# A change to a kernel

A Trainium2 kernel in raw Bass. Each change is traced through the code before it is run; then its result is given, and at the end why.

## The inputs

The reference program's inputs, by name, type and shape:

~~~text
L0_attn_hidden_states: float32 [1, 2048, 1024]
L0_attn_wq: float32 [1024, 1024]
L0_attn_bq: float32 [1024]
L0_attn_wk: float32 [1024, 1024]
L0_attn_bk: float32 [1024]
L0_attn_wv: float32 [1024, 1024]
L0_attn_bv: float32 [1024]
L0_attn_wl: float32 [1024, 1024]
L0_attn_bl: float32 [1024]
L0_ffn_w1: float32 [2752, 1024]
L0_ffn_w2: float32 [2752, 1024]
L0_ffn_w3: float32 [1024, 2752]
~~~

## The kernel

This version passes the check below. Parts that the changes do not touch are left out, as marked.

~~~python
from contextlib import ExitStack
import numpy as np
import concourse.bass as bass
from concourse import mybir
F32 = mybir.dt.float32
F16 = mybir.dt.float16
I32 = mybir.dt.int32
I8 = mybir.dt.int8
ALU = mybir.AluOpType
ACT = mybir.ActivationFunctionType
AX = mybir.AxisListType
ALL_MAX = bass.bass_isa.ReduceOp.max
P = 128
QUAD = 32
BANK = 512
EPS = 1e-5
X_SCALE = 2.0 ** 10
TINY = 2.0 ** -60
EXPONENT_BITS = 0x7F800000
BLOCK = 64
# ... lines 21 to 27 left out
def strict_compare(bound):
# ... lines 29 to 31 left out
    for k in range(2000):
        scale = np.float32(1.0 + k * 2.0 ** -23)
        bias = np.float32(np.float64(scale) * middle)
        off = abs(np.float64(bias) / np.float64(scale) - middle)
        if best is None or off < best[0]:
            best = (off, float(scale), -float(bias))
    return best[1], best[2]
COMPARE = [strict_compare(b) for b in BOUNDS]
# ... lines 40 to 44 left out
SUMMED = [k for k in range(LEVELS) if k != APART]
# ... lines 46 to 53 left out
class Count:
# ... lines 55 to 61 left out
    def wait(self, eng):
        eng.wait_ge(self.sem, self.base + self.off)
def layer(nc, x, wq, bq, wk, bk, wv, bv, w1, w2, w3, out):
    TOK, E = x.shape[-2:]
    FF = w1.shape[0]
    HD = QUAD
    HEADS = E // HD
    C = E // P
    T = TOK // P
    SB = TOK // BANK
    ST_BLOCK = BANK // P
    FT = FF // P
    REST = FF - FT * P
    NB = E // BLOCK
    HALVES = E // BANK
    GROUP = 2
    x_dram = x.rearrange("a s e -> (a s) e")
    x1_dram = nc.dram_tensor("x1", [TOK, E], F32).ap()
    x2_hi_dram = nc.dram_tensor("x2_hi_dram", [TOK, E], F16).ap()
    x2_lo_dram = nc.dram_tensor("x2_lo_dram", [TOK, E], F16).ap()
    with ExitStack() as whole:
# ... lines 83 to 108 left out
        attend_sync, attend_gpsimd, attend_vector, attend_scalar, attend_tensor, ff_raw, x1_out, x2_out, projected = attention(nc, locals())
        feed_sync, feed_gpsimd, feed_vector, feed_scalar, feed_tensor = feed_forward(nc, locals())
        def both(attend_program, feed_program, eng):
            feed = feed_program(eng)
            attend_program(eng, feed)
# ... lines 114 to 131 left out
def attention(nc, g):
    C, T, E, NB, FT, REST, HEADS, HD, ST_BLOCK = (g[k] for k in "C T E NB FT REST HEADS HD ST_BLOCK".split())
# ... lines 134 to 144 left out
    with ExitStack() as mine:
        def sb(name, shape, dt=F32):
            return mine.enter_context(nc.sbuf_tensor(name, shape, dt))
        wT_hi = sb("wT_hi", [P, 3, C, E], F16)
        wT_lo = sb("wT_lo", [P, 3, C, E], F16)
# ... lines 150 to 152 left out
        with nc.sbuf_tensor("w_raw0", [P, C, E], F32) as w_raw0:
            pass
        bias = sb("bias", [P, 3, E])
        x_nat = sb("x_nat", [P, 2, E])
        xT_hi = sb("xT_hi", [P, 2, C, P], F16)
        xT_lo = sb("xT_lo", [P, 2, C, P], F16)
# ... lines 159 to 177 left out
        x_turned = sem("x_turned")
        x_hi_done = sem("x_hi_done")
        x_lo_done = sem("x_lo_done")
        held = sem("held")
        def load_x(sp, n, slot):
# ... lines 183 to 189 stand in the diff
            seq.wait(dve)
# ... lines 191 to 197 stand in the diff
        def inv_std(pool, n):
            pool.wait_ge(var_ready, n + 1)
            nc.gpsimd.tensor_tensor(rstd[:], var_eps[:], power[:, 0:1], ALU.pow).then_inc(rstd_ready, 1)
        def norm_apply(dve, n, slot):
            dve.wait_ge(rstd_ready, n + 1)
            nc.vector.tensor_scalar(x_nat[:, slot], x_nat[:, slot], mean_var[:, 0:1], rstd[:, 0:1],
                                    ALU.subtract, ALU.mult).then_inc(normed, 1)
        def turn(rows, done):
            for h in range(2):
                for c in range(4 * h, 4 * h + 4):
                    last = nc.tensor.transpose(bank[:, TURN + h, (c % 4) * P:(c % 4 + 1) * P], rows[:, c * P:(c + 1) * P], ident[:])
                last.then_inc(done, 1)
        def split_hi(act, n, hi, turned, hi_done):
            for h in range(2):
                act.wait_ge(turned, 2 * n + h + 1)
                nc.scalar.activation(hi[:, 4 * h:4 * h + 4].rearrange("p c s -> p (c s)"), bank[:, TURN + h],
                                     ACT.Copy, scale=X_SCALE).then_inc(hi_done, 1)
        def split_lo(dve, n, lo, hi, hi_done, lo_done):
            for h in range(2):
                dve.wait_ge(hi_done, 2 * n + h + 1)
                nc.vector.scalar_tensor_tensor(lo[:, 4 * h:4 * h + 4].rearrange("p c s -> p (c s)"), bank[:, TURN + h], X_SCALE,
                                               hi[:, 4 * h:4 * h + 4].rearrange("p c s -> p (c s)"),
                                               ALU.mult, ALU.subtract).then_inc(lo_done, 1)
        RING = 4
        FILLS = C * 2
        PART = C // LOADS
# ... lines 224 to 226 left out
        with (nc.sbuf_tensor("w_raw1", [P, C, E], F32) as w_raw1, nc.sbuf_tensor("w_raw2", [P, C, E], F32) as w_raw2,
              nc.sbuf_tensor("part_max", [P, 3, LOADS], F32) as part_max,
              nc.sbuf_tensor("lo_abs", [P, E], F16) as lo_abs, nc.Block() as block):
            w_raw = [w_raw0, w_raw1, w_raw2]
            @block.sync
            def _(sp):
                for m in range(3):
                    rows = w_qkv[m].rearrange("(t p) d -> p t d", p=P)
                    for k in range(LOADS):
                        part = slice(k * PART, (k + 1) * PART)
                        sp.dma_start(w_raw[m][:, part], rows[:, part]).then_inc(w_in[m][k], 16)
# ... lines 238 to 240 left out
                for m in range(3):
                    sp.dma_start(bias[:, m], b_qkv[m].rearrange("(o n) -> o n", o=1).to_broadcast([P, E])).then_inc(bias_in, 16)
# ... lines 243 to 263 left out
            def _(dve):
# ... lines 265 to 271 left out
                def find_scale(m):
# ... lines 273 to 280 left out
                    seq.mark(nc.vector.tensor_scalar(un_scale[:, col], pow2[:, col], 2.0 ** -14 / X_SCALE, None, ALU.mult))
                    seq.wait(dve)
                    nc.vector.tensor_scalar(w_scale[:, col], inv_pow2[:, col], 2.0 ** 14, None, ALU.mult).then_inc(scale_set, 1)
# ... lines 284 to 286 left out
                for m in range(3):
                    dve.wait_ge(scale_set, m + 1)
                    for f in range(FILLS):
# ... lines 290 to 293 left out
                        nc.vector.scalar_tensor_tensor(wT_lo[dst], bank[:, n % RING], w_scale[:, m:m + 1], wT_hi[dst],
                                                       ALU.mult, ALU.subtract).then_inc(w_lo_done, 1)
# ... lines 296 to 303 left out
                split_lo(dve, 0, xT_lo[:, 0], xT_hi[:, 0], x_hi_done, x_lo_done)
# ... lines 305 to 307 left out
            def _(act):
# ... lines 309 to 314 left out
                for m in range(3):
                    act.wait_ge(scale_set, m + 1)
                    for f in range(FILLS):
# ... lines 318 to 320 left out
                        nc.scalar.activation(wT_hi[:, m, c, half * BANK:half * BANK + BANK], bank[:, n % RING],
                                             ACT.Copy, scale=w_scale[:, m:m + 1]).then_inc(w_hi_done, 1)
                        if half == 1 and n > 1:
                            look_at_lo(n // 2 - 1)
                split_hi(act, 0, xT_hi[:, 0], x_turned, x_hi_done)
                look_at_lo(3 * C - 1)
            @block.tensor
            def _(pe):
# ... lines 329 to 341 left out
                        last.then_inc(w_turned, 1)
                pe.wait_ge(normed, 1)
                turn(x_nat[:, 0], x_turned)
        qkv = sb("qkv", [P, 2, E])
# ... lines 346 to 351 stand in the diff
        p_diag = sb("p_diag", [P, QUAD, P])
        probs = sb("probs", [P, QUAD, HEADS])
        flipped = sb("flipped", [P, E])
        ff_raw = sb("ff_raw", [P, 2, E])
        stats2 = sb("stats2", [P, 2, 6])
        mean_var2 = sb("mean_var2", [P, 2])
        var_eps2 = sb("var_eps2", [P, 1])
# ... lines 359 to 376 left out
        var2_ready = sem("var2_ready")
        rstd2_ready = sem("rstd2_ready")
        normed2 = sem("normed2")
        x2_turned = sem("x2_turned")
        x2_hi_done = sem("x2_hi_done")
        x2_lo_done = sem("x2_lo_done")
        x2_out = sem("x2_out")
# ... lines 384 to 392 left out
        def all_steps(eng, step, tail, feed):
            first_steps(step)
            middle_steps(eng, step, feed)
            tail(feed)
        def first_steps(step):
            step(0, 0, None, attend=False, end=False)
            step(1, 1, None, end=False)
        def middle_steps(eng, step, feed):
            with eng.Fori(0, LOOP) as it:
# ... lines 402 to 404 left out
            step(T - 1, 1, None, normalize=False, feed=feed)
        IN_LOOP = (5, 4)
        assert FT == 2 + 3 * LOOP + 1 and REST
        def looks(n, u, it):
            if it is not None:
                places = [u * IN_LOOP[0] + k for k in range(IN_LOOP[u])]
                return [(it * 3 + 2 + q // 3, q % 3, it * 9 + 6 + q, P, q % 2, it * (5, 4)[q % 2] + 3 + q // 2 + 1, 1 + (q == 0))
                        for q in places]
            if n < 2:
                return [(j // 3, j % 3, j, P, j % 2, j // 2 + 1, 1) for j in range(3 * n, 3 * n + 3)]
# ... lines 415 to 420 stand in the diff
                sp.wait_ge(absmax_done, j + behind)
                if m == 2:
                    sp.sem_inc(held, 1)
                if m < 2:
# ... lines 425 to 428 left out
            def step(n, u, it, project=True, normalize=True, attend=True, end=True, feed=None):
                todo = looks(n, u, it)
                if normalize and not (it is None and n + 2 >= T):
# ... lines 432 to 435 left out
                if end:
                    store_x1(n - 2)
                if feed:
                    sp.wait_ge(projected, 6 * n + 2)
                    next(feed)
# ... lines 441 to 447 stand in the diff
                    next(feed)
                for look in todo[4:]:
                    load_ff(*look)
                if end:
                    store_x2(n - 2)
            def store_x1(n):
# ... lines 454 to 460 stand in the diff
            def tail(feed):
                sp.wait_ge(projected, 6 * T)
                sp.wait_ge(evacuated, 6 * T)
                sp.wait_ge(x2_out, 32 * (T - ST_BLOCK + 1))
                next(feed)
# ... lines 466 to 480 stand in the diff
            all_steps(sp, step, tail, feed)
            sp.wait_ge(x1_out, 16 * T)
            sp.wait_ge(x2_out, 32 * (T + 1))
        def gpsimd(pool, feed):
            def step(n, u, it, project=True, normalize=True, attend=True, end=True, feed=None):
                if normalize:
                    inv_std(pool, n + 1)
                if end:
                    residual(n - 2)
# ... lines 490 to 495 stand in the diff
                nc.gpsimd.tensor_tensor(x_res[:], x_res[:], flipped[:], ALU.add).then_inc(res_done, 1)
# ... lines 497 to 510 stand in the diff
        def vector(dve, feed):
            def evacuate(n, u, it, m, h):
                i = 2 * m + h
                cols = slice(h * BANK, (h + 1) * BANK)
# ... lines 515 to 519 left out
                nc.vector.scalar_tensor_tensor(qkv[:, m % 2, cols], bank[:, (6 * u + i) % PROJ_RING], un_scale[:, m:m + 1],
                                               bias[:, m, cols], ALU.mult, ALU.add).then_inc(evacuated, 1)
            def look_at(tile, m, j, rows, slot, times, behind):
                dve.wait_ge(ff_in[slot], 16 * times)
                if m < 2:
                    part, blocks = slice(0, rows), NB
                else:
                    part, blocks = slice(0, P), C * rows // BLOCK
                if rows == P:
                    to = absmax[:].rearrange("p t m b -> p (t m b)")[:, bass.ds(j * NB, NB)]
                else:
                    to = absmax[part, tile, m, 0:NB] if m < 2 else absmax[:, tile, m, 0::P // rows]
                nc.vector.tensor_reduce(to, ff_raw[part, slot, 0:blocks * BLOCK].rearrange("p (b e) -> p b e", e=BLOCK),
                                        AX.X, ALU.max, apply_absolute_value=True).then_inc(absmax_done, 1)
            def step(n, u, it, project=True, normalize=True, attend=True, end=True, feed=None):
# ... lines 535 to 540 left out
                if end:
                    weigh(n - 2)
                if attend:
                    evacuate(n - 1, 1 - u, it, 2, 1)
                if normalize:
                    norm_stats(dve, n + 1, 1 - u, (n + 1) // 2 + 1 if it is None else it + 2 + u)
                if end:
                    flip_context(n - 2)
                if attend:
                    turn_v(n)
                if normalize:
                    norm_apply(dve, n + 1, 1 - u)
                look()
                if end:
                    moments2(n - 2)
                if feed:
                    dve.wait_ge(absmax_done, 3 * FT + 3 + 2)
                    next(feed)
# ... lines 559 to 561 left out
                if feed:
                    next(feed)
                if attend:
                    center(n)
                    if feed:
                        next(feed)
                if end:
                    norm2(n - 2)
                if normalize:
                    split_lo(dve, n + 1, xT_lo[:, 1 - u], xT_hi[:, 1 - u], x_hi_done, x_lo_done)
                if attend:
                    flip_probs(n, end)
# ... lines 574 to 582 left out
                if project:
                    evacuate(n, u, it, 1, 0)
                look()
                if project:
                    evacuate(n, u, it, 1, 1)
# ... lines 588 to 595 stand in the diff
                look()
                if feed:
                    next(feed)
                if it is not None:
                    assert seq.off == MARKS
                    if u == 1:
                        seq.at(before_loop + LOOP * 2 * MARKS)
            def weigh(n):
                dve.wait_ge(context_done, n + 1)
                seq.wait(dve)
                nc.vector.tensor_tensor(probs[:], context, inv_sum[:].unsqueeze(2).to_broadcast([P, QUAD, HD]),
                                        ALU.mult).then_inc(ctx_read, 1)
            def flip_context(n):
                dve.wait_ge(ctx_read, n + 1)
                nc.vector.transpose(flipped[:].rearrange("p (h d) -> p d h", d=HD),
                                    probs[:].rearrange("p t d -> p d t")).then_inc(ctx_ready, 1)
            def turn_v(n):
                dve.wait_ge(evacuated, 6 * n)
                nc.vector.transpose(vT[:].rearrange("p t d -> p d t"),
# ... lines 615 to 621 stand in the diff
                seq.wait(dve)
                nc.vector.tensor_tensor(probs[:], scores, row_max[:].unsqueeze(2).to_broadcast([P, QUAD, HEADS]),
                                        ALU.subtract).then_inc(centered, 1)
            def norm2(n):
                dve.wait_ge(rstd2_ready, n + 1)
                dve.wait_ge(x1_out, 16 * (n + 1))
                nc.vector.tensor_scalar(x_res[:], x_res[:], mean_var2[:, 0:1], rstd2[:, 0:1],
                                        ALU.subtract, ALU.mult).then_inc(normed2, 1)
            def flip_probs(n, end):
                dve.wait_ge(exp_done, n)
                if end:
                    dve.wait_ge(res_done, n - 1)
                nc.vector.transpose(flipped[:].rearrange("p (t h) -> p t h", h=HEADS), probs[:]).then_inc(p_ready, 1)
            def sum_rows():
# ... lines 636 to 643 stand in the diff
                next(feed)
                flip_context(T - 2)
                next(feed)
                turn_v(T)
                next(feed)
                center(T)
                next(feed)
                flip_probs(T, True)
                moments2(T - 2)
                next(feed)
# ... lines 654 to 660 stand in the diff
                next(feed)
                moments2(T - 1)
# ... lines 663 to 672 stand in the diff
            all_steps(dve, step, tail, feed)
        def scalar(act, feed):
            def place(diag, compact, done):
                for rows in quadrants:
                    last = nc.scalar.activation(diag[rows, :, rows], compact[rows].rearrange("p (t h) -> p t h", h=HEADS), ACT.Copy)
                last.then_inc(done, 1)
            def step(n, u, it, project=True, normalize=True, attend=True, end=True, feed=None):
                if normalize:
# ... lines 681 to 691 stand in the diff
                        act.wait_ge(scores_done, n)
                    place(q_diag, qT[:].rearrange("p t h -> p (t h)"), q_placed)
                if feed:
                    next(feed)
            def exponential(n):
                act.wait_ge(centered, n)
                flat = probs[:].rearrange("p t h -> p (t h)")
                nc.scalar.activation(flat, flat, ACT.Exp, scale=float(1 / np.sqrt(np.float32(HD)))).then_inc(exp_done, 1)
            def place_probs(n, end):
                act.wait_ge(p_ready, n)
# ... lines 702 to 719 stand in the diff
            def project_one(n, u, it, m, with_lo, between=None, late=False):
                for h in range(2):
                    i = 2 * m + h
                    to = bank[:, (6 * u + i) % PROJ_RING]
# ... lines 724 to 727 left out
                    for c in range(C):
                        passes.append((xT_hi[:, u, c], wT_hi[:, m, c, cols]))
                        if with_lo:
                            passes.append((xT_hi[:, u, c], wT_lo[:, m, c, cols]))
                        passes.append((xT_lo[:, u, c], wT_hi[:, m, c, cols]))
# ... lines 733 to 741 left out
            def step(n, u, it, project=True, normalize=True, attend=True, end=True, feed=None,
                         with_lo=False):
                def score(first, last):
                    score_part(n, end, first, last)
                def mix(first, last):
                    mix_part(n, first, last)
                if project:
                    pe.wait_ge(x_lo_done, 2 * n + 2)
# ... lines 750 to 766 stand in the diff
                if first == 0:
                    pe.wait_ge(q_placed, n)
                    pe.wait_ge(k_ready, n)
                    if end:
# ... lines 771 to 775 left out
            def mix_part(n, first, last):
                if first == 0:
                    pe.wait_ge(p_placed, n)
                    pe.wait_ge(v_ready, n)
                for t in range(first, last):
# ... lines 781 to 805 stand in the diff
            has_lo = pe.value_load(lo_sum[0:1, 1:2].bitcast(I32))
            with pe.If(has_lo != 0):
                first_steps(step_with_lo)
                middle_steps(pe, step_with_lo, feed)
# ... lines 810 to 813 left out
        return sync, gpsimd, vector, scalar, tensor, ff_raw, x1_out, x2_out, projected
def feed_forward(nc, g):
    C, T, E, NB, FT, REST, SB, HALVES, GROUP, ST_BLOCK = (g[k] for k in "C T E NB FT REST SB HALVES GROUP ST_BLOCK".split())
# ... lines 817 to 825 left out
    SLOTS = 3
# ... lines 827 to 831 left out
    with ExitStack() as mine:
        def sb(name, shape, dt=F32):
            return mine.enter_context(nc.sbuf_tensor(name, shape, dt))
        inv_absmax = sb("inv_absmax", [P, FT + 1, 3, NB])
        w12T_hi = sb("w12T_hi", [P, 2, 2, C, P], F16)
        w12T_lo = sb("w12T_lo", [P, 2, 2, C, P], F16)
        w3T_hi = sb("w3T_hi", [P, 2, E], F16)
        w3T_lo = sb("w3T_lo", [P, 2, E], F16)
        hT_hi = sb("hT_hi", [P, 2, SB * BANK], F16)
        hidden = sb("hidden", [P, 2, BANK])
        hT_lo = sb("hT_lo", [P, 2, SB * BANK], F16)
        signs = sb("signs", [P, SIGN_RING, E], I8)
        w_nat = sb("w_nat", [P, SLOTS, E])
        half = sb("half", [P, 2, E], F16)
        step_part = sb("step_part", [P, E])
        x2T_hi = sb("x2T_hi", [P, T, C, P], F16)
        x2T_lo = sb("x2T_lo", [P, T, C, P], F16)
        acc = sb("acc", [P, T, E])
# ... lines 850 to 852 left out
        early_slots = [part[:].rearrange("p g (k e) -> p (g k) e", e=E)[:, i]
                       for part in (w3T_hi, w3T_lo, hT_hi, hT_lo) for i in range(part.shape[1] * part.shape[2] // E)]
        early_diag = [part[:, 1].rearrange("p m c s -> p (m c) s") for part in (w12T_hi, w12T_lo)]
# ... lines 856 to 871 left out
        held = sem("held3")
# ... lines 873 to 883 left out
        w_ready = sem("ffw_ready")
# ... lines 885 to 896 left out
        def rows_of(m, size):
            return (size, E) if m < 2 else (P, C * size)
        def per_block(table, r, v, size):
            m, ahead = UNIT[v]
            rows, cols = rows_of(m, size)
            if size == P:
                part = table[:].rearrange("p t m b -> p (t m b)")[:, bass.ds((r * 2 + ahead) * (3 * NB) + m * NB, NB)]
            else:
                part = table[0:rows, r * 2 + ahead, m, 0:NB] if m < 2 else table[:, r * 2 + ahead, m, 0::P // size]
            return part.unsqueeze(2).to_broadcast([rows, cols // BLOCK, BLOCK])
        def rounds(eng, body):
            body(0, FULL, opening=True)
            with eng.Fori(1, ROUNDS - 2) as r:
# ... lines 910 to 923 left out
        def free_slot(eng, v, k):
            at = v * LEVELS + k
            if at >= EARLY_SLOTS:
                eng.wait_ge(early_used, at - EARLY_SLOTS + 1)
            else:
                eng.wait_ge(projected, 6 * (T - 1) + (4 if at < 5 else 6))
# ... lines 930 to 941 left out
        def sync(sp):
            def load(r, v, size):
# ... lines 944 to 947 left out
                if v >= SLOTS:
                    sp.wait_ge(half_lo_done, unit - SLOTS + 1)
                    sp.sem_inc(held, 1)
# ... lines 951 to 955 left out
            def turn(r, v, size, halves=(0, 1)):
                m, ahead = UNIT[v]
                rows, par, unit = rows_of(m, size)[0], ahead % 2, r * 6 + v
                if m < 2:
                    if v >= AHEAD:
                        sp.wait_ge(hidden_done[1], (r * 2 + ahead - 2) * 2 + 3)
                        sp.sem_inc(held, 1)
                    first = size if m == 1 and size < P else 0
                    to = [w[:, par, 0 if first else m, :, first:first + size] for w in (w12T_hi, w12T_lo)]
                else:
                    for h in range(HALVES):
                        sp.wait_ge(down_read[h], r * T + 3)
                        sp.sem_inc(held, 1)
                    to = [w[:, par].rearrange("p (c s) -> p c s", s=P) for w in (w3T_hi, w3T_lo)]
                for i in halves:
                    sp.wait_ge((half_hi_done, half_lo_done)[i], unit + 1)
                    sp.sem_inc(held, 1)
                    sp.dma_start_transpose(to[i], half[0:rows, i]).then_inc(w_ready, 16)
            def body(r, sizes, opening=False):
                for w in range(WINDOWS):
                    v = AHEAD + 1 + w
                    if opening and w == 0:
                        turn(r, AHEAD - 1, P)
# ... lines 979 to 984 left out
                    if size_of(AHEAD + w - 1, sizes):
                        turn(r, AHEAD + w - 1, size_of(AHEAD + w - 1, sizes))
# ... lines 987 to 990 left out
            def load_acc(first, last):
                sp.wait_ge(g["x1_out"], 16 * T)
                sp.wait_ge(g["x2_out"], 32 * (T + 1))
# ... lines 994 to 996 left out
            def load_tokens(b):
                tiles = slice(b * ST_BLOCK, (b + 1) * ST_BLOCK)
                for part, dram in ((x2T_hi, x2_hi_dram), (x2T_lo, x2_lo_dram)):
                    sp.dma_start(part[:, tiles].rearrange("p t c s -> p t (c s)"),
# ... lines 1001 to 1003 left out
            yield
            load(0, 2, P)
            yield
            load_tokens(0)
            load_tokens(1)
            yield
            turn(0, 0, P, (0,))
            yield
            turn(0, 0, P, (1,))
            load(0, 3, P)
            yield
            for b in range(2, SB - 1):
                load_tokens(b)
            yield
            turn(0, 1, P)
            yield
            load(0, 4, P)
            yield
# ... lines 1022 to 1028 left out
        def gpsimd(pool):
            def divide(r, v, size):
# ... lines 1031 to 1034 left out
                part = w_nat[0:rows, slot, 0:cols].rearrange("p (b e) -> p b e", e=BLOCK)
                nc.gpsimd.tensor_tensor(part, part, per_block(inv_absmax, r, v, size), ALU.mult).then_inc(divided, 1)
            def step_apart(r, v, size):
# ... lines 1038 to 1044 left out
                pool.sem_inc(held, 1)
                nc.gpsimd.tensor_scalar(step_part[0:rows, 0:cols], w_nat[0:rows, slot, 0:cols], float(BOUNDS[APART]),
                                        2 * HALF_STEP[APART], ALU.is_gt, ALU.mult).then_inc(stepped, 1)
            def times_absmax(r, v, size):
# ... lines 1049 to 1052 left out
                nc.gpsimd.tensor_tensor(w_nat[0:rows, slot, 0:cols], w_nat[0:rows, slot, 0:cols], step_part[0:rows, 0:cols],
                                        ALU.add).then_inc(step_added, 1)
                pool.wait_ge(step_added, unit + 1)
                part = w_nat[0:rows, v % SLOTS, 0:cols].rearrange("p (b e) -> p b e", e=BLOCK)
                nc.gpsimd.tensor_tensor(part, part, per_block(absmax, r, v, size), ALU.mult).then_inc(rounded, 1)
            def low_half(r, v, size):
                pool.wait_ge(half_hi_done, r * 6 + v + 1)
                nc.gpsimd.tensor_tensor(part_of(half, v, size, 1), codes_of(v, size), part_of(half, v, size, 0),
                                        ALU.subtract).then_inc(half_lo_done, 1)
            def hidden_lo(r, p, sb_, rows):
# ... lines 1063 to 1065 left out
                nc.gpsimd.tensor_tensor(hT_lo[0:rows, p, cols], hidden[0:rows, par], hT_hi[0:rows, p, cols],
                                        ALU.subtract).then_inc(h_lo_done[par], 1)
            def add_down(r, st):
                pool.wait_ge(acc_in[st // ST_BLOCK], 16)
                pool.wait_ge(down_read[1], r * T + st + 4)
                nc.gpsimd.tensor_tensor(acc[:, st, BANK:], acc[:, st, BANK:], hidden[:, st % 2], ALU.add).then_inc(summed, 1)
# ... lines 1072 to 1100 left out
            pool.sem_inc(summed, 2)
            pool.sem_inc(rounded, 1)
            pool.sem_inc(stepped, EARLY)
            pool.sem_inc(step_added, EARLY)
            pool.wait_ge(ff_max, 1)
# ... lines 1106 to 1111 stand in the diff
            pool.wait_ge(early_set, 2 * LEVELS)
            for i in range(2):
                if i == 1:
                    divide(0, 2, P)
                pool.wait_ge(projected, 6 * (T - 1) + 2 + 2 * i)
                nc.gpsimd.tensor_tensor(early_diag[i][:, 0:LEVELS], early_steps[:, i].unsqueeze(2).to_broadcast([P, LEVELS, P]),
                                        ident[:].unsqueeze(1).to_broadcast([P, LEVELS, P]), ALU.mult).then_inc(diag_made, 1)
            yield
# ... lines 1120 to 1125 stand in the diff
            yield
            times_absmax(0, 2, P)
            step_apart(0, 3, P)
            pool.wait_ge(inv_ready, 3)
            rounds(pool, body)
        def scalar(act):
            def compare(r, steps, sizes):
                for v, k in steps:
                    size = size_of(v, sizes)
                    rows, cols = rows_of(UNIT[v][0], size)
                    unit = r * 6 + v
                    if k == 0:
                        act.wait_ge(divided, unit + 1)
                    act.wait_ge(sign_used, unit * STEPS + k + 1)
                    nc.scalar.activation(signs[0:rows, ring(v, k), 0:cols], w_nat[0:rows, v % SLOTS, 0:cols], ACT.Sign,
                                         scale=COMPARE[SUMMED[k]][0], bias=compare_bias[0:rows, SUMMED[k]:SUMMED[k] + 1]).then_inc(sign_set, 1)
            def early_signs(v, first, last):
                for k in range(first, last):
# ... lines 1144 to 1148 left out
                    nc.scalar.activation(early_slots[(v * LEVELS + k) % EARLY_SLOTS], w_nat[:, v], ACT.Sign, scale=COMPARE[k][0],
                                         bias=compare_bias[:, k:k + 1]).then_inc(early_sign, 1)
            def high_half(r, v, size):
# ... lines 1152 to 1155 left out
                nc.scalar.activation(part_of(half, v, size, 0), codes_of(v, size), ACT.Copy).then_inc(half_hi_done, 1)
            def silu(r, p, sb_, rows):
# ... lines 1158 to 1162 left out
                nc.scalar.activation(hidden[0:rows, par], bank[0:rows, GATE + par], ACT.Silu,
                                     scale=un_scale[0:rows, 0:1]).then_inc(silu_done, 1)
            def hidden_hi(r, p, sb_, rows):
                tile, par = r * 2 + p, sb_ % 2
                act.wait_ge(hidden_done[par], tile * 2 + sb_ // 2 + 2)
                nc.scalar.activation(hT_hi[0:rows, p, sb_ * BANK:(sb_ + 1) * BANK], hidden[0:rows, par], ACT.Copy).then_inc(h_hi_done, 1)
            def drain(r, st):
# ... lines 1170 to 1173 left out
                nc.scalar.activation(hidden[:, st % 2], down_bank(st, 1), ACT.Copy,
                                     scale=un_scale[:, 2:3]).then_inc(down_read[1], 1)
            def body(r, sizes, opening=False):
                for w in range(WINDOWS):
                    v = AHEAD + w
                    steps, turn = steps_of(w, sizes), size_of(v - 1, sizes)
                    if opening and w < 4:
                        if w == 0:
                            steps = steps[AHEAD_OF_TURN:]
                        silu(r, w // 2, w % 2 * 2, P)
                        if w > 0:
                            hidden_hi(r, (w - 1) // 2, (w - 1) % 2 * 2 + 1, P)
                        compare(r, portion(steps, 0, 4), sizes)
                        high_half(r, v - 1, P)
                        compare(r, portion(steps, 1, 4), sizes)
                        hidden_hi(r, w // 2, w % 2 * 2, P)
                        compare(r, portion(steps, 2, 4), sizes)
                        silu(r, w // 2, w % 2 * 2 + 1, P)
                        compare(r, portion(steps, 3, 4), sizes)
                        continue
                    if w < 4:
# ... lines 1195 to 1199 left out
                        if turn:
                            high_half(r, v - 1, turn)
# ... lines 1202 to 1207 left out
                    for i in range(tiles):
# ... lines 1209 to 1212 left out
                        if i == tiles // 2 - 1 and turn:
                            high_half(r, v - 1, turn)
            early_signs(0, 0, 2)
            yield
            early_signs(0, 2, 5)
            compare(0, first_units[2][:6], FULL)
            yield
# ... lines 1220 to 1222 left out
            yield
            early_signs(1, 2, 5)
            yield
            high_half(0, 0, P)
            early_signs(1, 5, 10)
            yield
            early_signs(1, 10, LEVELS)
            compare(0, first_units[2][9:], FULL)
            high_half(0, 1, P)
            compare(0, steps_of(0, FULL)[:AHEAD_OF_TURN], FULL)
            yield
            rounds(act, body)
        def vector(dve):
            V = nc.vector
            def sum_steps(r, steps, sizes):
                for v, k in steps:
                    rows, cols = rows_of(UNIT[v][0], size_of(v, sizes))
# ... lines 1240 to 1242 left out
                    part = signs[0:rows, ring(v, k), 0:cols]
# ... lines 1244 to 1252 left out
                    if k == 0:
                        V.tensor_scalar(to, part, HALF_STEP[SUMMED[0]], -HALF_STEP[APART], ALU.mult, ALU.add).then_inc(sign_used, 1)
                    else:
                        V.scalar_tensor_tensor(to, part, HALF_STEP[SUMMED[k]], before, ALU.mult, ALU.add).then_inc(sign_used, 1)
            def early_compares(v, first, last):
                for k in range(first, last):
# ... lines 1259 to 1263 left out
                    V.tensor_scalar(early_slots[(v * LEVELS + k) % EARLY_SLOTS], w_nat[:, v], float(BOUNDS[k]), -0.5,
                                    ALU.is_gt, ALU.add).then_inc(early_over, 1)
            def early_codes(v):
                dve.wait_ge(early_used, (v + 1) * LEVELS)
                total = bank[:, SUM + 2 * v:SUM + 2 * v + 2].rearrange("p b n -> p (b n)").rearrange("p (b e) -> p b e", e=BLOCK)
                V.scalar_tensor_tensor(w_nat[:, v].rearrange("p (b e) -> p b e", e=BLOCK), total, 1 / EARLY_GRID, per_block(absmax, 0, v, P),
                                       ALU.mult, ALU.mult).then_inc(rounded, 1)
            def hidden_value(r, p, sb_, rows):
# ... lines 1272 to 1276 left out
                V.scalar_tensor_tensor(hidden[0:rows, par], up, un_scale[0:rows, 1:2], hidden[0:rows, par],
                                       ALU.mult, ALU.mult).then_inc(hidden_done[par], 1)
# ... lines 1279 to 1281 left out
            def look_at_scales():
                for m in range(3):
                    then(V.tensor_reduce(top[:, m:m + 1], absmax[:, :, m], AX.XY, ALU.max))
                then(V.tensor_tensor(squares, absmax[:, :, 0:2], absmax[:, :, 0:2], ALU.mult))
                then(V.tensor_reduce(norms, squares, AX.X, ALU.add))
                then(V.tensor_tensor(norm_prod, norms[:, :, 0], norms[:, :, 1], ALU.mult))
# ... lines 1288 to 1297 left out
            def set_scales():
# ... lines 1299 to 1302 left out
                then(V.tensor_scalar(w_scale[:, 0:3], inv_pow2[:, 0:3], 2.0 ** 14, None, ALU.mult))
                for m in range(3):
                    last = V.tensor_scalar(absmax[:, :, m], absmax[:, :, m], w_scale[:, m:m + 1], None, ALU.mult)
                last.then_inc(scaled, 1)
            def set_un_scales():
                then(V.tensor_scalar(un_scale[:, 0:2], pow2[:, 0:2], 2.0 ** -14 / X_SCALE, None, ALU.mult))
                then(V.tensor_scalar(un_scale[:, 1:2], un_scale[:, 1:2], inv_pow2[:, 3:4], 2.0 ** -2, ALU.mult, ALU.mult))
                then(V.tensor_scalar(un_scale[:, 2:3], pow2[:, 2:3], pow2[:, 3:4], 2.0 ** (2 - 14), ALU.mult, ALU.mult))
            def add_down(r, st):
                dve.wait_ge(acc_in[st // ST_BLOCK], 16)
                dve.wait_ge(down_done[0], r * T + st + 1)
                V.scalar_tensor_tensor(acc[:, st, 0:BANK], down_bank(st, 0), un_scale[:, 2:3], acc[:, st, 0:BANK],
                                       ALU.mult, ALU.add).then_inc(down_read[0], 1)
# ... lines 1316 to 1342 left out
            for i in range(2):
                dve.sem_inc(hidden_done[i], 1)
                dve.sem_inc(h_lo_done[i], 1)
                dve.sem_inc(down_read[i], 3)
            dve.sem_inc(sign_used, SIGN_RING + EARLY * STEPS)
            dve.sem_inc(sign_set, EARLY * STEPS)
            yield
            first_reciprocals()
            yield
            floor_scales()
            yield
# ... lines 1354 to 1357 left out
            yield
            early_compares(0, 5, 9)
            yield
            early_compares(0, 9, LEVELS)
            yield
            sum_steps(0, first_units[2][4:ASIDE], FULL)
            yield
            early_compares(1, 0, 6)
            yield
            early_codes(0)
            yield
# ... lines 1369 to 1372 left out
            yield
            sum_steps(0, first_units[2][ASIDE + 1:ASIDE + 3], FULL)
            yield
            early_codes(1)
            yield
            sum_steps(0, first_units[2][ASIDE + 3:ASIDE + 4], FULL)
            yield
            sum_steps(0, first_units[2][ASIDE + 4:], FULL)
# ... lines 1381 to 1387 stand in the diff
                pe.wait_ge(x2_in[sb_], 32)
                pe.wait_ge(hidden_done[par], tile * 2 + sb_ // 2 + 1)
                if p == 0 and sb_ < 2:
                    for h in range(HALVES):
# ... lines 1392 to 1394 left out
                else:
                    products = tuple(((0, GATE, gate_done, P), (1, UP, up_done, P))[m] for m in part)
# ... lines 1397 to 1424 left out
                        nc.tensor.matmul(dst, hT_hi[k, p, toks], w3T_lo[k, p, cols], start=False, stop=False)
                        last = nc.tensor.matmul(dst, hT_lo[k, p, toks], w3T_hi[k, p, cols], start=False, stop=p == GROUP - 1)
                    last.then_inc(down_done[h], 1)
            def body(r, sizes, opening=False):
# ... lines 1429 to 1435 stand in the diff
                        continue
                    gate_up(r, w // 2, w % 2 * 2, sizes[w // 2])
                    gate_up(r, w // 2, w % 2 * 2 + 1, sizes[w // 2])
                pe.wait_ge(w_ready, (r * 6 + 6) * 32)
# ... lines 1440 to 1460 left out
            score = yield
            early_sums(0, 2, 7, score)
            early_sums(0, 7, LEVELS)
            early_sums(1, 0, 5)
# ... lines 1465 to 1474 stand in the diff
        "L0_ffn_w1", "L0_ffn_w2", "L0_ffn_w3"]
def kernel(**inputs):
    import concourse.bacc as bacc
    from concourse.bass_utils import run_bass_kernel_spmd
    nc = bacc.Bacc("TRN2", target_bir_lowering=False, num_devices=1)
    arrays, args = {}, []
    for name in _INS:
        a = np.ascontiguousarray(inputs[name])
        arrays[f"in_{name}"] = a
        args.append(nc.dram_tensor(f"in_{name}", a.shape, mybir.dt.from_np(a.dtype), kind="ExternalInput").ap())
# ... lines 1485 to 1489 left out
~~~

## The check

Each version is built for the chip and then run in the instruction-level simulator with its race detector on. The run must end, and the outputs must be finite and agree with the reference within bounds. A version can fail by a data race, a semaphore race, a deadlock, NaN or inf, wrong values, a read of memory that it has not written, or a refusal by the build. The simulator fills memory that was never written with NaN and refuses most reads of bytes that still belong to an earlier tile.

## Change 1, to the kernel above

~~~diff
--- before.py
+++ after.py
@@ -183,7 +183,7 @@
             sp.dma_start(x_nat[:, slot], x_dram[bass.ds(n * P, P), :]).then_inc(x_in[slot], 16)
         def load_res(sp, n):
             sp.dma_start(x_res[:], x_dram[bass.ds(n * P, P), :]).then_inc(res_in, 16)
-        def moments(dve, rows, part, mv, ve, ready):
+        def moments(dve, rows, part, mv, ve, ready, scale=1.0):
             for h in range(2):
                 last = nc.vector.bn_stats(part[:, h], rows[:, h * BANK:(h + 1) * BANK])
             seq.mark(last)
@@ -191,7 +191,7 @@
             dve.sem_inc(held, 1)
             seq.mark(nc.vector.bn_aggr(mv[:], part[:].rearrange("p h s -> p (h s)")))
             seq.wait(dve)
-            nc.vector.tensor_scalar(ve[:], mv[:, 1:2], EPS, None, ALU.add).then_inc(ready, 1)
+            nc.vector.tensor_scalar(ve[:], mv[:, 1:2], EPS, scale ** -2, ALU.add, ALU.mult).then_inc(ready, 1)
         def norm_stats(dve, n, slot, loaded):
             dve.wait_ge(x_in[slot], 16 * loaded)
             moments(dve, x_nat[:, slot], stats, mean_var, var_eps, var_ready)
@@ -346,6 +346,7 @@
         x_res = sb("x_res", [P, E])
         x2_hi = sb("x2_hi", [P, C, P], F16)
         x2_lo = sb("x2_lo", [P, C, P], F16)
+        x2_half = sb("x2_half", [P, E], F16)
         kT = sb("kT", [P, QUAD, HEADS])
         vT = sb("vT", [P, QUAD, HD])
         q_diag = sb("q_diag", [P, QUAD, P])
@@ -415,6 +416,15 @@
             first = 6 + 9 * LOOP
             return [(j // 3, j % 3, j, P if j < 3 * FT else REST, (j + 1 - first) % 2, (5, 4)[(j + 1 - first) % 2] * LOOP + 3 + (j - first) // 2 + 1, 1)
                     for j in range(first, first + 6)] if n == T - 2 else []
+        def turn_high2(eng, n):
+            eng.wait_ge(x2_out, 32 * (n + 1))
+            eng.wait_ge(x2_hi_done, n + 1)
+            eng.sem_inc(held, 1)
+            eng.dma_start_transpose(x2_hi[:], x2_half[:]).then_inc(x2_turned, 16)
+        def turn_low2(eng, n):
+            eng.wait_ge(x2_lo_done, n + 1)
+            eng.sem_inc(held, 1)
+            eng.dma_start_transpose(x2_lo[:], x2_half[:]).then_inc(x2_turned, 16)
         def sync(sp, feed):
             def load_ff(tile, m, j, rows, slot, times, behind):
                 first = tile * P
@@ -441,7 +451,7 @@
                 for look in todo[1:4]:
                     load_ff(*look)
                 if end and attend:
-                    sp.wait_ge(x2_turned, 2 * (n - 1))
+                    sp.wait_ge(x2_lo_done, n - 1)
                     load_res(sp, n - 1)
                 if feed:
                     sp.wait_ge(projected, 6 * n + 4)
@@ -454,7 +464,7 @@
                 sp.wait_ge(res_done, n + 1)
                 sp.dma_start(x1_dram[bass.ds(n * P, P), :], x_res[:]).then_inc(x1_out, 16)
             def store_x2(n):
-                sp.wait_ge(x2_lo_done, 2 * (n + 2))
+                sp.wait_ge(x2_turned, 32 * (n + 1))
                 sp.sem_inc(held, 1)
                 for dram, part in ((x2_hi_dram, x2_hi), (x2_lo_dram, x2_lo)):
                     sp.dma_start(dram[bass.ds(n * P, P), :], part[:].rearrange("p c s -> p (c s)")).then_inc(x2_out, 16)
@@ -466,15 +476,20 @@
                 store_x1(T - 2)
                 sp.wait_ge(q_placed, T)
                 sp.wait_ge(v_ready, T)
-                next(feed)
-                sp.wait_ge(x2_turned, 2 * (T - 1))
+                sp.wait_ge(x2_turned, 32 * (T - 2))
+                next(feed)
+                next(feed)
+                turn_high2(sp, T - 2)
+                sp.wait_ge(x2_lo_done, T - 1)
                 load_res(sp, T - 1)
-                next(feed)
+                turn_low2(sp, T - 2)
                 store_x2(T - 2)
                 next(feed)
                 store_x1(T - 1)
                 next(feed)
                 next(feed)
+                turn_high2(sp, T - 1)
+                turn_low2(sp, T - 1)
                 store_x2(T - 1)
             load_res(sp, 0)
             sp.sem_inc(x2_out, 32)
@@ -490,6 +505,10 @@
                     inv_std2(n - 2)
                 if feed:
                     next(feed)
+                if end:
+                    low2(n - 2)
+                if feed:
+                    next(feed)
             def residual(n):
                 pool.wait_ge(ctx_ready, n + 1)
                 pool.wait_ge(res_in, 16 * (n + 1))
@@ -497,14 +516,20 @@
             def inv_std2(n):
                 pool.wait_ge(var2_ready, n + 1)
                 nc.gpsimd.tensor_tensor(rstd2[:], var_eps2[:], power[:, 0:1], ALU.pow).then_inc(rstd2_ready, 1)
+            def low2(n):
+                pool.wait_ge(x2_turned, 32 * n + 16)
+                nc.gpsimd.tensor_tensor(x2_half[:], x_res[:], x2_half[:], ALU.subtract).then_inc(x2_lo_done, 1)
             def tail(feed):
                 residual(T - 2)
                 next(feed)
                 inv_std2(T - 2)
                 next(feed)
+                low2(T - 2)
+                next(feed)
                 residual(T - 1)
                 next(feed)
                 inv_std2(T - 1)
+                low2(T - 1)
             pool.memset(q_diag[:], 0.0).then_inc(diag_zero, 1)
             pool.memset(p_diag[:], 0.0).then_inc(diag_zero, 1)
             all_steps(pool, step, tail, feed)
@@ -588,8 +613,6 @@
                     dve.wait_ge(evacuated, 6 * n + 4)
                     nc.vector.transpose(kT[:].rearrange("p t h -> p h t"),
                                         qkv[:, 1].rearrange("p (h d) -> p h d", d=HD)).then_inc(k_ready, 1)
-                if end:
-                    split2_lo(n - 2)
                 look()
                 if project:
                     evacuate(n, u, it, 2, 0)
@@ -615,7 +638,7 @@
                                     qkv[:, 0].rearrange("p (h d) -> p d h", d=HD)).then_inc(v_ready, 1)
             def moments2(n):
                 dve.wait_ge(res_done, n + 1)
-                moments(dve, x_res[:], stats2, mean_var2, var_eps2, var2_ready)
+                moments(dve, x_res[:], stats2, mean_var2, var_eps2, var2_ready, X_SCALE)
             def center(n):
                 dve.wait_ge(scores_done, n)
                 seq.mark(nc.vector.tensor_reduce(row_max[:], scores, AX.X, ALU.max))
@@ -636,8 +659,6 @@
                 seq.mark(nc.vector.tensor_reduce(row_sum[:], probs[:], AX.X, ALU.add))
                 seq.wait(dve)
                 seq.mark(nc.vector.reciprocal(inv_sum[:], row_sum[:]))
-            def split2_lo(n):
-                split_lo(dve, n, x2_lo, x2_hi, x2_hi_done, x2_lo_done)
             def tail(feed):
                 weigh(T - 2)
                 evacuate(T - 1, 1, None, 2, 1)
@@ -654,7 +675,6 @@
                 sum_rows()
                 norm2(T - 2)
                 next(feed)
-                split2_lo(T - 2)
                 next(feed)
                 weigh(T - 1)
                 flip_context(T - 1)
@@ -663,10 +683,8 @@
                 next(feed)
                 norm2(T - 1)
                 next(feed)
-                split2_lo(T - 1)
             before_loop = 3 * 4 + 2 + 2 + 5
             dve.sem_inc(absmax_done, 2)
-            dve.sem_inc(x2_lo_done, 2)
             dve.wait_ge(consts_set, 5 + LEVELS)
             seq.at(3 * 4 + 2)
             dve.wait_ge(bias_in, 48)
@@ -681,11 +699,15 @@
                     split_hi(act, n + 1, xT_hi[:, 1 - u], x_turned, x_hi_done)
                 if attend:
                     exponential(n)
+                if end:
+                    halve2(n - 2)
+                    turn_high2(act, n - 2)
+                if attend:
                     place_probs(n, end)
                 if feed:
                     next(feed)
                 if end:
-                    split2_hi(n - 2)
+                    turn_low2(act, n - 2)
                 if project:
                     act.wait_ge(q_ready, n + 1)
                     if attend:
@@ -702,18 +724,20 @@
                 if end:
                     act.wait_ge(context_done, n - 1)
                 place(p_diag, flipped[:], p_placed)
-            def split2_hi(n):
-                act.wait_ge(x2_out, 32 * (n + 1))
-                split_hi(act, n, x2_hi, x2_turned, x2_hi_done)
+            def halve2(n):
+                act.wait_ge(normed2, n + 1)
+                if not (isinstance(n, int) and n == 0):
+                    act.wait_ge(x2_turned, 32 * n)
+                nc.scalar.activation(x2_half[:], x_res[:], ACT.Copy).then_inc(x2_hi_done, 1)
             def tail(feed):
                 next(feed)
                 exponential(T)
                 next(feed)
                 place_probs(T, True)
                 next(feed)
-                split2_hi(T - 2)
-                next(feed)
-                split2_hi(T - 1)
+                halve2(T - 2)
+                next(feed)
+                halve2(T - 1)
             act.wait_ge(diag_zero, 2)
             all_steps(act, step, tail, feed)
         def tensor(pe, feed):
@@ -750,17 +774,9 @@
                     project_one(n, u, it, 0, with_lo, score if attend else None)
                 if normalize:
                     pe.wait_ge(normed, n + 2)
-                    if end:
-                        pe.wait_ge(x2_lo_done, 2 * (n - 1))
                     turn(x_nat[:, 1 - u], x_turned)
                 if project:
                     project_one(n, u, it, 1, with_lo)
-                if end:
-                    if normalize:
-                        pe.wait_ge(x_lo_done, 2 * (n + 2))
-                    else:
-                        pe.wait_ge(x2_lo_done, 2 * (n - 1))
-                    turn2(n - 2)
                 if project:
                     project_one(n, u, it, 2, with_lo, mix if attend else None, late=True)
             def score_part(n, end, first, last):
@@ -781,25 +797,16 @@
                     ins = nc.tensor.matmul(context[:, t], p_diag[:, t], vT[:, t], start=True, stop=True)
                 if last == QUAD:
                     ins.then_inc(context_done, 1)
-            def turn2(n):
-                pe.wait_ge(normed2, n + 1)
-                turn(x_res[:], x2_turned)
             def tail(feed):
                 def score(first, last):
                     score_part(T, True, first, last)
                 def mix(first, last):
                     mix_part(T, first, last)
-                def last_turn():
-                    pe.wait_ge(x2_lo_done, 2 * T)
-                    turn2(T - 1)
                 pe.wait_ge(evacuated, 6 * (T - 1) + 4)
                 next(feed)
                 pe.wait_ge(evacuated, 6 * T)
                 feed.send(score)
-                pe.wait_ge(x2_lo_done, 2 * (T - 1))
-                turn2(T - 2)
                 feed.send(mix)
-                feed.send(last_turn)
             def step_with_lo(n, u, it, **parts):
                 step(n, u, it, with_lo=True, **parts)
             pe.wait_ge(lo_known, 1)
@@ -1106,6 +1113,7 @@
             nc.gpsimd.partition_all_reduce(top_all[:], top[:], P, ALL_MAX).then_inc(ff_max_all, 1)
             pool.wait_ge(inv_ready, 1)
             divide(0, 0, P)
+            yield
             pool.wait_ge(ff_floor, 1)
             nc.gpsimd.tensor_tensor(top_all[:, 3:4], pow2[:, 3:4], power[:, 1:2], ALU.pow).then_inc(ff_root, 1)
             divide(0, 1, P)
@@ -1120,6 +1128,7 @@
             yield
             low_half(0, 0, P)
             step_apart(0, 2, P)
+            yield
             divide(0, 3, P)
             yield
             low_half(0, 1, P)
@@ -1381,7 +1390,6 @@
             yield
             rounds(dve, body)
         def tensor(pe):
-            hooks = []
             def gate_up(r, p, sb_, rows, part=(0, 1)):
                 tile, par = r * 2 + p, sb_ % 2
                 toks = slice(sb_ * ST_BLOCK, (sb_ + 1) * ST_BLOCK)
@@ -1429,7 +1437,6 @@
                 for w in range(4):
                     if opening and w == 0:
                         gate_up(r, 0, 0, P, (0,))
-                        hooks[0]()
                         gate_up(r, 0, 1, P, (0,))
                         gate_up(r, 0, 0, P, (1,))
                         gate_up(r, 0, 1, P, (1,))
@@ -1465,10 +1472,8 @@
             mix = yield
             early_sums(1, 5, 10, mix)
             early_sums(1, 10, LEVELS)
-            last_turn = yield
             yield
             pe.wait_ge(rounded, EARLY + 1)
-            hooks.append(last_turn)
             rounds(pe, body)
         return sync, gpsimd, vector, scalar, tensor
 _INS = ["L0_attn_hidden_states", "L0_attn_wq", "L0_attn_bq", "L0_attn_wk", "L0_attn_bk", "L0_attn_wv", "L0_attn_bv",
~~~

### Trace

1. The diff, in order.
- `moments` gains `scale`; `ve` becomes `(var + EPS) * scale ** -2`.
- New SBUF buffer `x2_half` [P, E] F16.
- New `turn_high2` and `turn_low2`: DMA transposes from `x2_half` into `x2_hi` and `x2_lo`, each adding 16 to `x2_turned`.
- SP: `load_res` waits `x2_lo_done >= n-1`, `store_x2` waits `x2_turned >= 32*(n+1)`, and the tail is reordered.
- Pool: `low2` is added in the step and tail; two yields are added in the feed.
- DVE: `split2_lo` and the seed `sem_inc(x2_lo_done, 2)` go; `moments2` passes X_SCALE.
- ACT: `halve2` and both transposes in the step; `halve2` in the tail.
- PE: `turn2`, `last_turn`, `hooks` and their waits go.

2. Values. With `scale=1.0` the added multiply is by 1. With 2^10, `ve` is (var+eps)·2^-20 and the power gives 1024/std, so `x_res` after `norm2` is already x·X_SCALE. `halve2` rounds it to F16 (a few thousand, within range) and `low2` gives the remainder, the same pair as before. Does anyone need unscaled `x_res` afterwards? `store_x1` reads it before `norm2` (`dve.wait_ge(x1_out, 16 * (n + 1))`), and `load_res` overwrites it next. Nothing printed does.

3. Layout. The old `turn` put column c*P+p of row s at [p, c, s]. The new call has out [P, C, P] and in [P, E]. The passing `sp.dma_start_transpose(to[i], half[0:rows, i])` has the same form for w12T, which is contracted against x2T. The Trainium skill asks for a 2-byte dtype, an SBUF destination, an SP or ACT issuer and a partition count that is a multiple of 16. All hold. The Pool subtraction mixes F32 and F16 in SBUF as `hidden_lo` does, and each element is read and written at its own place.

4. Semaphore counts in the loop, n=2 (tile 0). `halve2(0)` waits normed2>=1 and x2_turned>=0, then x2_hi_done=1. `turn_high2(0)` waits x2_out>=32, supplied by `sp.sem_inc(x2_out, 32)`, and brings x2_turned to 16. `low2(0)` waits 16 and makes x2_lo_done=1. `turn_low2(0)` waits 1 and brings x2_turned to 32. `store_x2(0)` waits 32 and takes x2_out to 64.
Tile 5: `halve2` waits 160, high reaches 176, `low2` waits 32·5+16=176, low reaches 192, the store waits 192. The low transpose cannot be issued before the high one is complete, since `low2` sits between, so no partial sum can meet another's wait. Removing the seed of 2 matches the new one-per-tile count.

5. Buffer reuse. `x2_half`: written by `halve2(n)` after x2_turned>=32n, when the low transpose of n-1 has read it; rewritten by `low2` after the high transpose. `x2_hi` and `x2_lo`: rewritten after x2_out>=32(n+1), the store of n-1. For `turn_low2` that wait was made earlier on the same queue. `x_res`: its last readers are `halve2` and `low2`. `load_res(n-1)` waits `x2_lo_done >= n-1`, that is `low2(n-2)`, which itself follows `halve2(n-2)` through the transpose. The store of x1 was waited for by `norm2`. Closed.

6. PSUM. `turn(x_nat)` no longer waits for the x2 readers of the TURN banks, but nobody puts x2 there now. The readers of tile n are covered by `pe.wait_ge(x_lo_done, 2 * n + 2)` at the head of the step. The last x tile's reads finish before PE gets past the head of step T-1, so later feed use is ordered too.

7. Can steps block each other? ACT now waits for `norm2(n-2)` before `place_probs`. DVE runs `norm2` before `flip_probs(n)`, which waits exp_done, and `exponential(n)` precedes `halve2`. `norm2` needs rstd2 (Pool, before `low2`) and x1_out (SP, early in the step). `turn_high2(n-2)` needs `store_x2(n-3)`, the end of SP's previous step. No cycle.

8. Two transposing streams. The Trainium skill warns that transposes in flight from SP and from ACT corrupt each other. ACT issues for tiles up to T-3; SP issues weight turns. SP's nexts: two in step T-1 (up to `load(0, 2, P)`), then the tail's first (`load_tokens` 0 and 1). `sp.wait_ge(x2_turned, 32 * (T - 2))` stands before the next that runs `turn(0, 0, P, (0,))`. That value is full completion of tile T-3. Tiles T-2 and T-1 are turned by SP itself. Closed by that wait, which `store_x2(T-3)` at the end of SP's step T-1 already makes for the same value.

9. Tail deadlock: SP waits half_lo_done>=1 in `turn(0, 0, P, (1,))` before `turn_high2(T-2)`. Is `low_half(0,0)` behind `low2(T-2)` on Pool? Segments now are: S1 to `divide(0,0)`; S2 root, `divide(0,1)`, diagonals, `divide(0,2)`; S3 empty; S4 `low_half(0,0)`, `step_apart(0,2)`; S5 `divide(0,3)`; S6 `low_half(0,1)`. Nexts: two in step T-1 (S1, `low2(T-3)`, S2); in the tail S3 after `residual(T-2)`, S4 after `inv_std2(T-2)`, then `low2(T-2)`, S5, `residual(T-1)`, S6. So `low_half(0,0)` comes first. It needs `high_half(0,0)`, ACT's fifth segment, run before `halve2(T-2)`.

10. Onward. `low2(T-2)` releases `load_res(T-1)`, then `residual(T-1)`. S5's `divide(0,3)` needs `load(0, 3, P)`, issued before `turn_high2(T-2)`. SP's `turn(0, 1, P)` needs `low_half(0,1)` in S6 and ACT's sixth segment, run after `halve2(T-2)`. Then `halve2(T-1)` waits 32(T-1), met by `turn_low2(T-2)`. `turn_high2(T-1)` waits x2_out>=32T, the store of T-2. The chain ends.

11. Step T-1: Pool's S2 (ff_root) now follows `low2(T-3)`, which needs DVE's `norm2(T-3)`. DVE runs `floor_scales` before that `norm2`. Should it wait for ff_root there would be a cycle; its body is left out. The new yield separates exactly the ff_floor wait from `divide(0,0)`, and nothing printed shows such a wait. DVE's total of nexts is unchanged, with the root's likely user in a later segment.

12. Generators. PE lost one `send` and one yield together. SP keeps five nexts after the x2_out wait. Pool gained two nexts and two yields. ACT still has two in the step and four in the tail. `held` is already incremented by several engines and nobody waits on it.

13. Memory. `x2_half` adds 2 KiB and shifts kT through ff_raw and the small buffers. Feed buffers reuse attention's addresses. With E=1024 and T=16, which fits the waits, `x2T_lo` block 2 ends no later than about qkv's end, at an unshifted address. Block 3 and `acc` are loaded only after x2_out is final, when `x2_half` is dead. Feed's own total is about 196 KiB plus `signs` against about 198 KiB for attention's printed buffers, so the two peaks are close. SIGN_RING and some allocations are left out, so no exact total can be formed.

14. Weighing. No fault is found. The riskiest new access is ACT's transpose beside SP's weight transposes, closed by SP's wait for x2_turned >= 32 * (T - 2), made in `store_x2(T-3)` and again in the tail. The residual risks are the unseen body of `floor_scales` and the unseen small allocations. The forecast is a pass.

Verdict before the run: it passes the check (chance of passing: 80 in 100).

### Result

The version passed the check. It also gave the right result on a Trainium2 chip.

## Why change 1 passed

A near version failed with a data race:

~~~text
RaceCondition: Serialization hazard (transpose DMA then transpose DMA): the earlier instruction completes at semaphore $206 >= 32 and engine Activation has only waited for $206 >= 0 when the current instruction issues; two descriptor streams (different issuing engines or SWDGE queues) may have crossbar transposes in flight at the same time. On trn2 both complete with status ok while whole source rows can land in the wrong columns of both destinations. Make that engine wait for the value the earlier instruction completes at, its full completion count: a smaller count, or waiting only until the earlier instruction has issued, is not enough.
Earlier instruction:
[cut]
~~~

From that version to this one:

~~~diff
--- before.py
+++ after.py
@@ -417,4 +417,13 @@
             return [(j // 3, j % 3, j, P if j < 3 * FT else REST, (j + 1 - first) % 2, (5, 4)[(j + 1 - first) % 2] * LOOP + 3 + (j - first) // 2 + 1, 1)
                     for j in range(first, first + 6)] if n == T - 2 else []
+        def turn_high2(eng, n):
+            eng.wait_ge(x2_out, 32 * (n + 1))
+            eng.wait_ge(x2_hi_done, n + 1)
+            eng.sem_inc(held, 1)
+            eng.dma_start_transpose(x2_hi[:], x2_half[:]).then_inc(x2_turned, 16)
+        def turn_low2(eng, n):
+            eng.wait_ge(x2_lo_done, n + 1)
+            eng.sem_inc(held, 1)
+            eng.dma_start_transpose(x2_lo[:], x2_half[:]).then_inc(x2_turned, 16)
         def sync(sp, feed):
             def load_ff(tile, m, j, rows, slot, times, behind):
@@ -468,8 +477,11 @@
                 sp.wait_ge(q_placed, T)
                 sp.wait_ge(v_ready, T)
-                next(feed)
-                next(feed)
+                sp.wait_ge(x2_turned, 32 * (T - 2))
+                next(feed)
+                next(feed)
+                turn_high2(sp, T - 2)
                 sp.wait_ge(x2_lo_done, T - 1)
                 load_res(sp, T - 1)
+                turn_low2(sp, T - 2)
                 store_x2(T - 2)
                 next(feed)
@@ -477,4 +489,6 @@
                 next(feed)
                 next(feed)
+                turn_high2(sp, T - 1)
+                turn_low2(sp, T - 1)
                 store_x2(T - 1)
             load_res(sp, 0)
@@ -688,4 +702,5 @@
                 if end:
                     halve2(n - 2)
+                    turn_high2(act, n - 2)
                 if attend:
                     place_probs(n, end)
@@ -693,5 +708,5 @@
                     next(feed)
                 if end:
-                    turn_low2(n - 2)
+                    turn_low2(act, n - 2)
                 if project:
                     act.wait_ge(q_ready, n + 1)
@@ -715,12 +730,4 @@
                     act.wait_ge(x2_turned, 32 * n)
                 nc.scalar.activation(x2_half[:], x_res[:], ACT.Copy).then_inc(x2_hi_done, 1)
-                act.wait_ge(x2_out, 32 * (n + 1))
-                act.wait_ge(x2_hi_done, n + 1)
-                act.sem_inc(held, 1)
-                act.dma_start_transpose(x2_hi[:], x2_half[:]).then_inc(x2_turned, 16)
-            def turn_low2(n):
-                act.wait_ge(x2_lo_done, n + 1)
-                act.sem_inc(held, 1)
-                act.dma_start_transpose(x2_lo[:], x2_half[:]).then_inc(x2_turned, 16)
             def tail(feed):
                 next(feed)
@@ -731,8 +738,5 @@
                 halve2(T - 2)
                 next(feed)
-                turn_low2(T - 2)
-                next(feed)
                 halve2(T - 1)
-                feed.send(lambda: turn_low2(T - 1))
             act.wait_ge(diag_zero, 2)
             all_steps(act, step, tail, feed)
@@ -1135,5 +1139,4 @@
             rounds(pool, body)
         def scalar(act):
-            hooks = []
             def compare(r, steps, sizes):
                 for v, k in steps:
@@ -1191,6 +1194,4 @@
                             hidden_hi(r, (w - 1) // 2, (w - 1) % 2 * 2 + 1, P)
                         compare(r, portion(steps, 0, 4), sizes)
-                        if w == 0:
-                            hooks[0]()
                         high_half(r, v - 1, P)
                         compare(r, portion(steps, 1, 4), sizes)
@@ -1237,8 +1238,6 @@
             early_signs(1, 10, LEVELS)
             compare(0, first_units[2][9:], FULL)
-            yield
             high_half(0, 1, P)
             compare(0, steps_of(0, FULL)[:AHEAD_OF_TURN], FULL)
-            hooks.append((yield))
             yield
             rounds(act, body)
~~~

The weakest place was the tail, where weight transposes issued from SP meet the x2 transposes. The deciding rule is stated by both the message and the Trainium skill's DMA page: transposes of two streams must not be in flight together, and the later stream waits for the earlier one's full count.

Here ACT issues x2 transposes only for tiles up to T-3. Before the feed segment holding `turn(0, 0, P, (0,))`, SP executes `sp.wait_ge(x2_turned, 32 * (T - 2))`, the full count of tile T-3. Afterwards SP itself issues `turn_high2` and `turn_low2` for T-2 and T-1, so ACT issues no transpose after SP's first.

The near version kept T-2 and T-1 on ACT: the transpose inside `halve2`, `turn_low2(T - 2)`, and a hook run inside `rounds`. SP's weight turns ran in the same stretch, and no printed ACT line waits for `w_ready`. That fits the message: Activation had waited only for 0 of a semaphore that completes at 32. The pair was cut. Likely the earlier one is `turn(0, 0, P, (1,))`, which brings `w_ready` to 32, and the current one is an ACT x2 transpose. The near version also lacked the line `sp.wait_ge(x2_turned, 32 * (T - 2))` in SP's tail, though `store_x2(T-3)` waits for the same value before it; its absence alone was not run.

The trace in hindsight. The forecast was right. Step 8 decided it, naming the two-stream rule and the SP wait. Step 12 is false: "SP keeps five nexts after the x2_out wait"; the tail has six there, before and after the change, so the conclusion of an unchanged count stands. The Pool segment walk in steps 9 and 10 recounts correctly. Step 11 rested on the unseen body of `floor_scales`, and step 13 on left-out allocations. The passing build and run, and the correct chip result, settle both doubts for this version.

To carry over. When PE transposes are replaced by DMA transposes issued from ACT beside SP's own, find the last transpose of one stream and the first of the other, and check that the later issuer waits for the earlier's full completion count, or that one engine issues both.
